# A change to a kernel

A Trainium2 kernel in raw Bass. Each change is traced through the code before it is run; then its result is given, and at the end why.

## The inputs

The reference program's inputs, by name, type and shape:

~~~text
x: float32 [16, 128, 1024]
ctx_4096: float32 [16, 128, 1024]
g_xattn: float32 [1]
g_ffn: float32 [1]
L0_xattn_weight: float32 [128, 128, 3]
L0_ffn_gate_w: float32 [1024, 8]
L0_ffn_up_w: float32 [1024, 2048]
L0_ffn_down_w: float32 [2048, 1024]
L0_ffn_fc1_w: float32 [1024, 512]
L0_ffn_fc2_w: float32 [512, 1024]
L0_ffn_expert_w: float32 [512, 512]
L0_ffn_ln_gamma: float32 [1024]
L0_ffn_ln_beta: float32 [1024]
~~~

## The kernel

This version passes the check below. Parts that the changes do not touch are left out, as marked.

~~~python
from contextlib import ExitStack
import concourse.bass as bass
from concourse import mybir
ALU = mybir.AluOpType
ACT = mybir.ActivationFunctionType
AX = mybir.AxisListType
F32 = mybir.dt.float32
F16 = mybir.dt.float16
BF16 = mybir.dt.bfloat16
I32 = mybir.dt.int32
RMAX = bass.bass_isa.ReduceOp.max
RADD = bass.bass_isa.ReduceOp.add
P = 128
LN_EPS = 1e-5
COS_EPS = 1e-8
LOG_ACT = 10
# ... lines 17 to 21 left out
def flamingo_block(nc, x, ctx, g_xattn, g_ffn, w_xattn, w_gate, w_up, w_down, w_fc1, w_fc2,
                   w_expert, ln_gamma, ln_beta, out):
    B, C, T = x.shape
    INT = w_up.shape[1]
# ... lines 26 to 28 left out
    IT = INT // P
    LT = LAT // P
    BB = 4
    NB = B // BB
    TOK = BB * C
    UT = LT + IT
    HALF = T // 2
    G = 3
    NR = 4
    CH = T // 32
    UIN = 16
    with ExitStack() as es:
        def sb(name, shape, dt):
            return es.enter_context(nc.sbuf_tensor(name, shape, dt))
        def ps(name, shape):
            return es.enter_context(nc.psum_tensor(name, shape, F32))
# ... lines 45 to 51 stand in the diff
        up_raw = big[:, :].rearrange("p (k i) -> p k i", k=KB)
        dn = big[:, :].bitcast(F16).rearrange("p (c s h) -> p c s h", c=IT, s=2)
# ... lines 54 to 56 left out
        w2 = w2_raw[:, :, :].bitcast(F16).rearrange("p l (s h) -> p l s h", s=2)
        gate = sb("gate", [P, KB, 2 * NE], F16)
# ... lines 59 to 71 left out
        gam = lgb[:, LT * TOK:LT * TOK + T]
        bet = lgb[:, LT * TOK + T:]
        ring_f = sb("ring", [P, NR, T], F32)
        ring = ring_f[:, :, :].bitcast(F16).rearrange("p r (s k i) -> p r s k i", s=2, k=KB)
        wx_raw = ring_f[:, 3, 0:G * P]
        gate_raw = ring_f[:, 3, G * P:G * P + KB * NE].rearrange("p (k e) -> p k e", k=KB)
# ... lines 78 to 80 left out
        work = sb("work", [P, 2, T], F32)
        hi_tmp = work[:, 1, :].bitcast(F16).rearrange("p (b h) -> p b h", b=2)
        y = sb("y", [P, T], F32)
# ... lines 84 to 98 stand in the diff
        x_buf = [work[:, 0, :], work[:, 1, :], x_tail[:, 0, :], x_tail[:, 1, :]]
        prod_first = [w2_raw[:, 2, :], w2_raw[:, 3, :]]
# ... lines 101 to 126 left out
        rs = sb("rs", [P, 3, 2], F32)
        LX, L1, LY = range(3)
# ... lines 129 to 131 left out
        rs_x = sb("rs_x", [P, 2, BB], F32)
# ... lines 133 to 146 left out
        e_in, f2_in, f1_in, gb_in = sem("e_in"), sem("f2_in"), sem("f1_in"), sem("gb_in")
        upraw_in = [sem(f"upraw_in{k}") for k in range(KB)]
        dnraw_in = [sem(f"dnraw_in{k}") for k in range(IT)]
        x_in = [sem(f"x_in{k}") for k in range(2)]
# ... lines 151 to 153 left out
        u_in = [sem(f"u_in{k}") for k in range(2)]
        shift_out = sem("shift_out")
        sim_in = [sem(f"sim_in{k}") for k in range(2)]
        fc1_out = [sem(f"fc1_out{k}") for k in range(LT)]
        ring_in = [sem(f"ring_in{k}") for k in range(NR)]
        stg_out = [sem(f"stg_out{k}") for k in range(NR)]
        simrow_out, edge_out = sem("simrow_out"), sem("edge_out")
        out_done = sem("out_done")
# ... lines 162 to 174 left out
        dn_rdy = [sem(f"dn_rdy{k}") for k in range(2)]
        prod1, prod0 = sem("prod1"), sem("prod0")
        prod_used = sem("prod_used")
        part_rdy = sem("part_rdy")
        pads_rdy = sem("pads_rdy")
        sums_done, s0_rdy, nrm_rdy, simo_rdy = sem("sums_done"), sem("s0_rdy"), sem("nrm_rdy"), sem("simo_rdy")
        first_col_rdy, next_col_done = sem("first_col_rdy"), sem("next_col_done")
        var_rdy = [sem(f"var_rdy{k}") for k in range(3)]
        std_rdy = [sem(f"std_rdy{k}") for k in range(3)]
        rs_rdy = [sem(f"rs_rdy{k}") for k in range(3)]
        f_hi, f_rdy = sem("f_hi"), sem("f_rdy")
        p_done, comb, left_sum = sem("p_done"), sem("comb"), sem("left_sum")
        xn_rdy, tr_done, xt_hi, xt_rdy = sem("xn_rdy"), sem("tr_done"), sem("xt_hi"), sem("xt_rdy")
        home_rdy = sem("home_rdy")
        up_done, up_evac = sem("up_done"), sem("up_evac")
        relu_rdy, sq_hid, h_hi, h_rdy = sem("relu_rdy"), sem("sq_hid"), sem("h_hi"), sem("h_rdy")
        l_hi, l_rdy = sem("l_hi"), sem("l_rdy")
        gate_done, rw_rdy = sem("gate_done"), sem("rw_rdy")
# ... lines 193 to 206 stand in the diff
        SCALE_T = 12
        DN_SPLIT = {12: (0, 2), 13: (2, 4), 14: (4, 6), 15: (6, 8), 16: (8, 9), 17: (9, 10), 18: (10, 11),
# ... lines 209 to 218 stand in the diff
            return lgb[:, LT * TOK + (c - IT + 2) * T:LT * TOK + (c - IT + 3) * T]
        block = es.enter_context(nc.Block())
        @block.sync
        def _(sp):
            def ahead(value):
                return value if isinstance(value, int) else sp.snap(sp.to_reg(value))
# ... lines 225 to 230 stand in the diff
                    sp.wait_ge(prod_used, 2 * q)
                sp.dma_start(scr[0], ctx[bass.ds(q, 1)].rearrange("o p t -> p (o t)"))\
                    .then_inc(ctx_in, 16)
            def store_sims(m):
                sp.wait_ge(simo_rdy, m + 1)
                first = BB * T * m
                sp.dma_start(side_dram[bass.ds(first + 2, BB * T)].rearrange("(c t) -> c t", t=32), simo[:, 0, :])\
                    .then_inc(simrow_out, 16)
                sp.dma_start(self_dram[bass.ds(first, BB * T)].rearrange("(c t) -> c t", t=32), simo[:, 1, :])\
                    .then_inc(simrow_out, 16)
            def store_first_sims():
                sp.wait_ge(simo_rdy, 1)
                sp.dma_start(side_dram[2:2 + BB * T].rearrange("(c t) -> c t", t=P), sums_0[:, 1, 0:P])\
# ... lines 244 to 295 stand in the diff
                sp.wait_ge(edge_out, 16)
                if j >= 2:
# ... lines 298 to 300 left out
                    sp.wait_ge(gate_w_rdy, 1)
                sims_into(j, b)
# ... lines 303 to 310 stand in the diff
                        sp.wait_ge(up_done, UT * n + t - NR + 1)
                    if first and t < LT:
                        sp.wait_ge(fc1_out[t], 16)
                    elif first:
# ... lines 315 to 320 stand in the diff
                            load_ctx(m, 0)
                            sp.wait_ge(home_rdy, BB * m - 1)
                            load_x(m, 0, 0)
                            if not first:
# ... lines 325 to 337 stand in the diff
                .then_inc(g_in, 16)
            sp.dma_start(ctx_first[:, 0, :], ctx[0]).then_inc(ctx_first_in[0], 16)
            load_x(0, 0, 0)
            load_x(0, 1, 1)
# ... lines 342 to 357 left out
            for j in range(2, BB):
                first_unfold(j)
                first_sims(j)
                for k in (UP_ORDER[0:3], UP_ORDER[3:8])[j - 2]:
                    if k == KB - 2:
                        sp.wait_ge(fc1_rdy, LT)
                    if k == 0:
# ... lines 365 to 384 stand in the diff
            def products(m, j):
                q = BB * m + j
# ... lines 387 to 394 stand in the diff
                pool.tensor_tensor(scr[0], scr[0], scr[0], ALU.mult).then_inc(prod0, 1)
# ... lines 396 to 411 stand in the diff
                pool.tensor_tensor(home[:, j, :], work[:, j % 2, :], bet, ALU.add).then_inc(home_rdy, 1)
            def dn_lo(c):
# ... lines 414 to 416 left out
                pool.tensor_tensor(dn[:, c, LO, :], dn_raw(c), dn[:, c, HI, :], ALU.subtract)\
                    .then_inc(dn_rdy[1], 1)
# ... lines 419 to 441 left out
            pool.drain().then_inc(pads_rdy, 1)
# ... lines 443 to 450 left out
            for j in range(BB):
                pool.wait_ge(f_hi, j + 1)
                pool.tensor_tensor(fp[j][:, 1, 1:T + 1], scr[j % 2], fp[j][:, 0, 1:T + 1], ALU.subtract)\
                    .then_inc(f_rdy, 1)
# ... lines 455 to 460 left out
            def keep_first(j):
# ... lines 462 to 464 left out
                pool.tensor_scalar(home[:, j, :], x_buf[j], 1.0, 1.0, ALU.mult, ALU.mult)\
                    .then_inc(home_rdy, 1)
# ... lines 467 to 476 left out
            def up_half(n, first=False):
                for j in range(BB):
# ... lines 479 to 481 left out
                            .then_inc(amax_all, 1)
# ... lines 483 to 494 stand in the diff
                    pool.tensor_scalar(bet, bet, th[:, 1:2], 1.0, ALU.mult, ALU.mult)
                    pool.drain()
                    for k in range(BB):
                        pool.tensor_tensor(home[:, k, :], home[:, k, :], bet, ALU.add)
            def down_half(n, phase_a):
                for j in range(BB if phase_a else BB - 1):
                    finish(n, j)
                    if phase_a:
                        keep(n + 1, j)
            up_half(0, first=True)
            down_half(0, True)
            with pool.Fori(1, NB - 1) as n:
                up_half(n)
                down_half(n, True)
            down_half(NB - 1, False)
        @block.scalar
        def _(act):
            def std(k, q):
                act.wait_ge(var_rdy[k], q + 1)
                act.activation(sd[:, k, 1:2], sd[:, k, 0:1], ACT.Sqrt).then_inc(std_rdy[k], 1)
# ... lines 515 to 539 stand in the diff
                act.wait_ge(rs_rdy[L1], q + 1)
                act.activation(scr[j % 2 if first else 0], x_buf[j] if first else work[:, j % 2, :],
                               ACT.Identity, bias=rs[:, L1, 1:2], scale=rs[:, L1, 0:1]).then_inc(xn_rdy, 1)
            def xt_his(m, j, h):
                bank = first_turn_bank(j, h) if isinstance(m, int) and m == 0 else psP[:, h, :]
                act.wait_ge(tr_done, 2 * (BB * m + j) + h + 1)
                act.activation(xT[:, 4 * h:4 * h + 4, 0, P * j:P * j + P],
                               bank.rearrange("p (k t) -> p k t", k=4), ACT.Copy).then_inc(xt_hi, 1)
            def finish(n, j):
                q = BB * n + j
                std(LY, q)
# ... lines 551 to 559 stand in the diff
                    act.wait_ge(out_done, 16 * (BB * n + j))
                act.activation(y[:, :], psS[:, :], ACT.Copy, scale=c_s).then_inc(s_evac, 1)
            def up_half(n, phase_a, first=False):
                m = n + 1
                for t in range(UT):
                    if first and t < NR:
                        for it in range(NR * t, NR * t + NR):
# ... lines 567 to 571 left out
                    if first and t == LT + 8:
                        for k in range(NR):
                            act.wait_ge(stg_out[k], 16 * (IT // NR))
                    act.wait_ge(up_done, UT * n + t + 1)
# ... lines 576 to 579 left out
                    else:
                        i = IT * n + t - LT
                        buf = hbuf[:, t % 2, :]
                        if t >= LT + 2:
                            act.wait_ge(h_rdy, i - 1)
                        act.activation(buf, bank, ACT.Relu, scale=2.0 ** HID_SHIFT).then_inc(relu_rdy, 1)
                        act.wait_ge(sq_hid, i + 1)
# ... lines 587 to 594 stand in the diff
                        for l in range(*W2_SPLIT.get(t, (0, 0))):
# ... lines 596 to 611 left out
            def dn_split_hi(c):
                act.wait_ge(scale_rdy, 5)
                if c >= 2:
                    act.wait_ge(dn_rdy[c % 2], c // 2)
                act.activation(dn[:, c, HI, :], dn_raw(c), ACT.Copy, scale=wsc[:, WDN:WDN + 1])\
                    .then_inc(dn_hi, 1)
            def tile_hi(it):
                act.wait_ge(scale_rdy, 3)
                if it >= NR:
                    act.wait_ge(stg_out[it % NR], 16 * (it // NR))
                act.activation(staging[:, it % NR, 0, :, :], up_raw[:, :, P * it:P * it + P], ACT.Copy,
                               scale=wsc[:, WUP:WUP + 1]).then_inc(stg_hi, 1)
            def tile_out(it):
                act.wait_ge(stg_rdy, it + 1)
                act.dma_start(pair_dram[LT + it], staging[:, it % NR].rearrange("p s k i -> p (s k i)"))\
                    .then_inc(stg_out[it % NR], 16)
# ... lines 628 to 652 stand in the diff
                        yh = y[:, HALF * h:HALF * h + HALF]
                        act.activation(yh, yh, ACT.Identity, bias=rs[:, LY, 1:2], scale=rs[:, LY, 0:1])\
                            .then_inc(nrm_half, 1)
                    for h in range(2):
                        act.wait_ge(fin_half, h + 1)
                        act.dma_start(out[B - 1][:, HALF * h:HALF * h + HALF], y[:, HALF * h:HALF * h + HALF])\
                            .then_inc(out_done, 16)
            def up_squares(k):
# ... lines 661 to 664 left out
                elif n == 1:
                    act.wait_ge(u_in[0], UIN)
                act.activation(squares[n % 2], up_raw[:, k, :], ACT.Square).then_inc(sq_rdy, 1)
            def w2_evac(l):
                act.wait_ge(w2_done, l + 1)
                if l == 2:
                    act.wait_ge(part_rdy, 1)
# ... lines 672 to 682 left out
            ctx_squares(0)
# ... lines 684 to 694 stand in the diff
                act.wait_ge(eT_done, k + 1)
                act.activation(ET[:, k, :], up_bank[k], ACT.Copy).then_inc(eT_rdy, 1)
            act.wait_ge(scale_rdy, 1)
            act.wait_ge(wxT_done, 1)
            act.activation(wx[:, :, 0, :], psM[:, 0:G * P].rearrange("p (g o) -> p g o", g=G), ACT.Copy,
                           scale=wsc[:, WX:WX + 1]).then_inc(wx_hi, 1)
            act.activation(gate[:, :, 0:NE], gate_raw, ACT.Copy, scale=wsc[:, WG:WG + 1]).then_inc(gate_hi, 1)
# ... lines 702 to 705 left out
            act.wait_ge(part_rdy, 1)
            for t in range(LT):
                act.activation(fc1_staging[:, t, 0], fc1_raw[:, :, P * t:P * t + P], ACT.Copy,
                               scale=wsc[:, WF1:WF1 + 1]).then_inc(fc1_hi, 1)
# ... lines 710 to 730 left out
            act.wait_ge(tr_done, 2 * BB)
            act.wait_ge(rs_rdy[L1], BB)
            for b in range(2):
                act.wait_ge(u_in[b], 2 * UIN)
            act.wait_ge(home_rdy, BB)
# ... lines 736 to 743 left out
        def _(dve):
            def half_stats(k, src, h):
                dve.bn_stats(st[:, k, h, :], src[:, HALF * h:HALF * h + HALF])
            def stats(k, src, mvk, sdk, halves=(0, 1)):
# ... lines 748 to 752 left out
                dve.tensor_scalar(sdk[:, 0:1], mvk[:, 1:2], LN_EPS, None, ALU.add).then_inc(var_rdy[k], 1)
# ... lines 754 to 767 left out
            def normalise(k, q, src, scale, halves=(0, 1)):
                stats(k, src, mv[:, k, :], sd[:, k, :], halves)
                scale_bias(k, q, scale, mv[:, k, :], sd[:, k, :], rs[:, k, :])
            def sum_products(m, j, which):
                first = isinstance(m, int) and m == 0
                q = BB * m + j
                if which == 1:
                    dve.wait_ge(prod1, q + 1)
                    if j == 0 and not (isinstance(m, int) and m <= 1):
                        dve.wait_ge(out_done, 16 * BB * (m - 1))
                    src = prod_first[j % 2] if first else sides_a[:, 0:T]
                else:
                    dve.wait_ge(prod0, q + 1)
                    src = ctx_first[:, j, :] if first else scr[0]
                dve.transpose(y[:, :], src).then_inc(prod_used, 1)
                dve.drain()
                dve.tensor_reduce(part[:, which, CH * j:CH * j + CH],
                                  y[:, :].rearrange("p (c a) -> p c a", a=32), AX.X, ALU.add)
                if which == 0 and j == BB - 1:
                    dve.drain().then_inc(part_rdy, 1)
                else:
                    dve.drain()
            def cosines(m):
# ... lines 791 to 810 left out
                if not (isinstance(m, int) and m == 0):
                    dve.wait_ge(simrow_out, 32 * m)
# ... lines 813 to 815 left out
            def first_cosines():
# ... lines 817 to 820 left out
                dve.drain().then_inc(part_rdy, 1)
# ... lines 822 to 839 left out
                dve.reciprocal(nt_0[:, :, 0:P], nt_0[:, :, 0:P])
# ... lines 841 to 850 stand in the diff
                    dve.scalar_tensor_tensor(out=fc1_staging[:, t, 1], in0=fc1_raw[:, :, P * t:P * t + P],
                                             scalar=wsc[:, WF1:WF1 + 1], in1=fc1_staging[:, t, 0],
                                             op0=ALU.mult, op1=ALU.subtract).then_inc(fc1_rdy, 1)
            def combine(m, j):
                first = isinstance(m, int) and m == 0
                q = BB * m + j
                xr = x_buf[j] if first else work[:, j % 2, :]
                b = j % 2 if first else 0
                if first:
# ... lines 860 to 865 stand in the diff
                    xh = xr[:, t0:t0 + HALF]
                    left, right = scr[b][:, 0:HALF], scr[b][:, HALF:T]
# ... lines 868 to 886 left out
                    half_stats(L1, xr, h)
                    if first and j == 0 and h == 0:
# ... lines 889 to 896 stand in the diff
                    for h in range(2):
                        dve.bn_stats(st_x[:, j, h, :], x_buf[j][:, HALF * h:HALF * h + HALF])
# ... lines 899 to 904 left out
                dve.drain().then_inc(var_rdy[LX], BB)
                dve.wait_ge(std_rdy[LX], BB)
# ... lines 907 to 919 left out
                dve.drain().then_inc(rs_rdy[LX], BB)
            def xt_los(m, j, halves=(0, 1)):
                for h in halves:
                    bank = first_turn_bank(j, h) if isinstance(m, int) and m == 0 else psP[:, h, :]
                    dve.wait_ge(xt_hi, 2 * (BB * m + j) + h + 1)
                    dst = xT[:, 4 * h:4 * h + 4, :, P * j:P * j + P]
                    dve.tensor_tensor(dst[:, :, 1, :], bank.rearrange("p (k t) -> p k t", k=4),
                                      dst[:, :, 0, :], ALU.subtract).then_inc(xt_rdy, 1)
# ... lines 928 to 936 left out
            def take_r(n, j):
                q = BB * n + j
                dve.wait_ge(r_done, q + 1)
                dve.wait_ge(s_evac, q + 1)
                dve.scalar_tensor_tensor(out=y[:, :], in0=psR[:, :], scalar=rw[:, j:j + 1], in1=y[:, :],
                                         op0=ALU.mult, op1=ALU.add).then_inc(r_evac, 1)
            def y_stats(n, j):
                dve.drain()
                normalise(LY, BB * n + j, y, 1.0)
# ... lines 946 to 964 left out
            def dn_lo(c):
                dve.wait_ge(dn_hi, c + 1)
                dve.scalar_tensor_tensor(out=dn[:, c, LO, :], in0=dn_raw(c), scalar=wsc[:, WDN:WDN + 1],
                                         in1=dn[:, c, HI, :], op0=ALU.mult, op1=ALU.subtract)\
                    .then_inc(dn_rdy[0], 1)
            def tile_lo(it):
                dve.wait_ge(stg_hi, it + 1)
                dve.scalar_tensor_tensor(out=staging[:, it % NR, 1, :, :], in0=up_raw[:, :, P * it:P * it + P],
                                         scalar=wsc[:, WUP:WUP + 1], in1=staging[:, it % NR, 0, :, :],
                                         op0=ALU.mult, op1=ALU.subtract).then_inc(stg_rdy, 1)
# ... lines 975 to 977 left out
            def norm_scale(k, turn):
                dve.wait_ge(amax_all, turn)
                pow2(k, k + 1, amr[:, k:k + 1], 2.0 ** -24, 63.5)
            def up_half(n, phase_a, first=False):
                m = n + 1
                for t in range(UT):
# ... lines 984 to 987 left out
                    if t < LT:
                        dve.wait_ge(l_hi, LT * n + t + 1)
                        dve.scalar_tensor_tensor(out=lat[:, t, 1, :], in0=bank, scalar=2.0 ** LAT_SHIFT,
                                                 in1=lat[:, t, 0, :], op0=ALU.mult, op1=ALU.subtract)\
                            .then_inc(up_evac, 1)
                    else:
                        i = IT * n + t - LT
                        dve.wait_ge(relu_rdy, i + 1)
                        dve.scalar_tensor_tensor(out=hbuf[:, t % 2, :], in0=bank, scalar=0.0,
                                                 in1=hbuf[:, t % 2, :], op0=ALU.max, op1=ALU.mult)
# ... lines 998 to 1013 stand in the diff
                    if first and t == SCALE_T:
# ... lines 1015 to 1025 left out
                                dn_lo(c)
                routing(n)
# ... lines 1028 to 1053 stand in the diff
                for h in range(2):
                    yh = y[:, HALF * h:HALF * h + HALF]
# ... lines 1056 to 1080 left out
            dve.scalar_tensor_tensor(out=wx[:, :, 1, :], in0=psM[:, 0:G * P].rearrange("p (g o) -> p g o", g=G),
                                     scalar=wsc[:, WX:WX + 1], in1=wx[:, :, 0, :], op0=ALU.mult,
                                     op1=ALU.subtract).then_inc(wx_rdy, 1)
# ... lines 1084 to 1117 left out
        def _(pe):
# ... lines 1119 to 1135 left out
            def xattn(m, j, h):
                first = isinstance(m, int) and m == 0
                q = BB * m + j
                b = j % 2 if first else 0
                if h == 1:
                    pe.wait_ge(comb, 2 * q + 1)
                elif first:
                    pe.wait_ge(u_in[b], UIN * (j // 2 + 1))
                    if j == 0:
                        pe.wait_ge(wx_rdy, 1)
                        pe.wait_ge(s0_rdy, 1)
                    if j > 0:
                        pe.wait_ge(comb, 2 * j)
                else:
                    pe.wait_ge(u_in[0], UIN * (q - 1))
                    pe.wait_ge(xt_rdy, 2 * q)
                t0 = HALF * h
                for g in range(G):
                    for n, (w, v) in enumerate(((0, 0), (0, 1), (1, 0))):
                        mm = pe.matmul(psP[:, g, :], wx[:, g, w, :], U[b][:, g, v, t0:t0 + HALF],
                                       start=(n == 0), stop=(n == 2))
                mm.then_inc(p_done, 1)
            def turn(m, j):
                pe.wait_ge(xn_rdy, BB * m + j + 1)
                for h in range(2):
                    for k in range(4):
                        mm = pe.transpose(psP[:, h, P * k:P * k + P],
                                          scr[0][:, P * (4 * h + k):P * (4 * h + k) + P], ident[:, :])
                    mm.then_inc(tr_done, 1)
            def turn_first(j, h):
# ... lines 1166 to 1173 left out
                mm.then_inc(tr_done, 1)
            def up_half(n, phase_a):
                m = n + 1
                pe.wait_ge(xt_rdy, 2 * BB * m)
                for t in range(UT):
                    pe.wait_ge(ring_in[t % NR], 16 * (n * (UT // NR) + t // NR + 1))
                    if t >= NR:
                        pe.wait_ge(up_evac, UT * n + t - NR + 1)
# ... lines 1182 to 1188 left out
                    mm.then_inc(up_done, 1)
# ... lines 1190 to 1203 left out
            def shared(j, i0, i1, first=False):
                for i in range(i0, i1):
                    if first:
                        pe.wait_ge(dn_rdy[i % 2], i // 2 + 1)
                    for a, b in ((0, HI), (0, LO), (1, HI)):
                        for h in range(2):
                            mm = pe.matmul(psS[:, HALF * h:HALF * h + HALF], hT[:, i, a, P * j:P * j + P],
                                           dn[:, i, b, HALF * h:HALF * h + HALF],
                                           start=(i == 0 and a == 0 and b == HI),
                                           stop=(i == IT - 1 and a == 1))
                return mm
# ... lines 1215 to 1223 left out
            def down_half(n, phase_a, first=False):
                m = n + 1
                for j in range(BB):
                    q = BB * n + j
                    if j == 0:
                        pe.wait_ge(up_evac, UT * (n + 1) - 2)
                        pe.wait_ge(h_rdy, IT * (n + 1) - 2)
                        if first:
# ... lines 1232 to 1247 stand in the diff
                        pe.wait_ge(up_evac, UT * (n + 1))
                    if not phase_a and j == BB - 1:
                        for h in range(2):
# ... lines 1251 to 1257 stand in the diff
            for j in range(BB):
                first_sums(j)
            pe.drain().then_inc(sums_done, 1)
            pe.wait_ge(small_in, 32)
            for g in range(G):
# ... lines 1263 to 1318 left out
            up_half(NB - 1, False)
            down_half(NB - 1, False)
_INS = ["x", "ctx_4096", "g_xattn", "g_ffn", "L0_xattn_weight", "L0_ffn_gate_w", "L0_ffn_up_w",
        "L0_ffn_down_w", "L0_ffn_fc1_w", "L0_ffn_fc2_w", "L0_ffn_expert_w", "L0_ffn_ln_gamma",
        "L0_ffn_ln_beta"]
def kernel(**inputs):
# ... lines 1325 to 1331 stand in the diff
        arrays[f"in_{name}"] = a
        args.append(nc.dram_tensor(f"in_{name}", a.shape, mybir.dt.from_np(a.dtype), kind="ExternalInput").ap())
    out = nc.dram_tensor("out_rows", tuple(inputs["x"].shape), F32, kind="ExternalOutput").ap()
# ... lines 1335 to 1337 left out
~~~

## The check

Each version is built for the chip and then run in the instruction-level simulator with its race detector on. The run must end, and the outputs must be finite and agree with the reference within bounds. A version can fail by a data race, a semaphore race, a deadlock, NaN or inf, wrong values, a read of memory that it has not written, or a refusal by the build. The simulator fills memory that was never written with NaN and refuses most reads of bytes that still belong to an earlier tile.

## Change 1, to the kernel above

~~~diff
--- before.py
+++ after.py
@@ -45,7 +45,7 @@
         def sem(name):
             return es.enter_context(nc.semaphore(name))
         pair_dram = nc.dram_tensor("pair_scratch", (UT, P, 2 * KB * P), F16, kind="Internal").ap()
-        shift_dram = nc.dram_tensor("shift_scratch", (2, P, G, 2, T), F16, kind="Internal").ap()
+        shift_dram = nc.dram_tensor("shift_scratch", (BB, P, G, 2, T), F16, kind="Internal").ap()
         side_dram = nc.dram_tensor("side_scratch", (B * T + 2,), F32, kind="Internal").ap()
         self_dram = nc.dram_tensor("self_scratch", (B * T,), F32, kind="Internal").ap()
         big = sb("big", [P, IT * T], F32)
@@ -84,15 +84,17 @@
         scr_a = sb("scr", [P, T], F32)
         sides_a = sb("sides", [P, T + 2], F32)
         side_a = sb("sim_side", [P, T + 2], F32)
+        u_buf = sb("u_buf", [P, G, T], F32)
+        f_pair = sb("f_pair", [P, T + 2], F32)
         squares = [y[:, :].bitcast(BF16), sides_a[:, 0:T].bitcast(BF16)]
         hbuf = side_a[:, 0:1024].rearrange("p (b t) -> p b t", b=2)
         def as_pairs(buf):
             return buf.bitcast(F16).rearrange("p (s t) -> p s t", s=2)
         spare = [hid[:, 2 * T + (T + 2) * k:2 * T + (T + 2) * (k + 1)] for k in range(5)]
         scr = [scr_a[:, :], spare[3][:, 0:T]]
-        fp = [as_pairs(b) for b in (sides_a[:, :], spare[2], spare[0], spare[1])]
-        fp_flat = [b.bitcast(F16) for b in (sides_a[:, :], spare[2], spare[0], spare[1])]
-        U = [ring_f[:, 0:G, :].bitcast(F16).rearrange("p g (s t) -> p g s t", s=2),
+        fp = [as_pairs(b) for b in (f_pair[:, :], spare[2], spare[0], spare[1])]
+        fp_flat = [b.bitcast(F16) for b in (f_pair[:, :], spare[2], spare[0], spare[1])]
+        U = [u_buf[:, :, :].bitcast(F16).rearrange("p g (s t) -> p g s t", s=2),
              lgb[:, 0:G * T].bitcast(F16).rearrange("p (g s t) -> p g s t", g=G, s=2)]
         sim_side = [side_a[:, :], spare[4]]
         sim_self = [ring_f[:, 3, :], bet]
@@ -193,14 +195,12 @@
         s_done, r_done, s_evac, r_evac = sem("s_done"), sem("r_done"), sem("s_evac"), sem("r_evac")
         y_nrm, y_fin = sem("y_nrm"), sem("y_fin")
         r_half, nrm_half, fin_half = sem("r_half"), sem("nrm_half"), sem("fin_half")
-        SIM_T = 2
         UP_ORDER = [2, 3, 4, 5, 6, 7, 0, 1]
         UP_SQ = ((), (), (4, 5), (0, 1))
         UP_SQ_MID = ((), (2, 3), (6, 7), ())
         W2_SQ = ((0, 1, 2), (3,), (), ())
         W2_WITH = ((2,), (3,), (), ())
         SUMS_T = 16
-        LNX_T = 18
         W2_SPLIT = {4: (0, 2), 5: (2, 4)}
         DN_LOAD = {4: (0, 2), 5: (2, 5), 6: (5, 8), 7: (8, 11), 8: (11, 14), 9: (14, 16)}
         DN_SQUARE = {t + 2: c for t, c in DN_LOAD.items()}
@@ -209,10 +209,17 @@
                     19: (11, 12)}
         DN_LATE = range(12, IT)
         SIM_STEP = 3
-        S_CUTS = (9, 12)
-        S_CUTS_0, S_CUTS_00 = (10, 13), (12, 14)
-        def sim_tile(first, j):
-            return NR + SIM_STEP * j if first else SIM_T + 4 * j
+        TURN, FIRST_HALF, SECOND_HALF = range(3)
+        IN_SHARED = ({2: FIRST_HALF, 12: SECOND_HALF}, {3: TURN, 7: FIRST_HALF, 11: SECOND_HALF},
+                     {3: TURN, 7: FIRST_HALF, 11: SECOND_HALF}, {2: TURN, 5: FIRST_HALF, 8: SECOND_HALF})
+        IN_FIRST_SHARED = {10: FIRST_HALF, 14: SECOND_HALF}
+        def sim_tile(j):
+            return NR + SIM_STEP * j
+        def f_tile(j):
+            return sim_tile(j) + 2
+        def x_loads(m, j):
+            per_slot = (BB + 2, 2)[j % 2]
+            return 16 * (1 + per_slot * (m - 1) + (BB if j % 2 == 0 else 0) + j // 2 + 1)
         def dn_raw(c):
             if c < IT - 2:
                 return big[:, (c + 2) * T:(c + 3) * T]
@@ -225,6 +232,10 @@
             def load_x(m, j, slot):
                 sp.dma_start(work[:, slot, :], x[bass.ds(BB * m + j, 1)].rearrange("o p t -> p (o t)"))\
                     .then_inc(x_in[slot], 16)
+            def store_out(n, j):
+                sp.wait_ge(y_fin, ahead(BB * n + j + 1))
+                sp.dma_start(out[bass.ds(BB * n + j, 1)].rearrange("o p t -> p (o t)"), y[:, :])\
+                    .then_inc(out_done, 16)
             def load_ctx(m, j):
                 q = BB * m + j
                 if j > 0:
@@ -244,52 +255,52 @@
                     .then_inc(simrow_out, 16)
                 sp.dma_start(self_dram[0:BB * T].rearrange("(c t) -> c t", t=P), sums_0[:, 0, 0:P])\
                     .then_inc(simrow_out, 16)
-            def shifts_out(j):
+            def shifts_out(slot, buf):
                 for k in range(G):
-                    sp.dma_start(shift_dram[j % 2][:, k], fp[j][:, :, k:k + T]).then_inc(shift_out, 16)
-            def unfold_into(j):
-                rows = shift_dram[j % 2].rearrange("c k s t -> (c k) s t").rearrange("(g p) s t -> p g s t", p=P)
-                sp.dma_start(U[j % 2], rows).then_inc(u_in[j % 2], 16)
+                    sp.dma_start(shift_dram[slot][:, k], fp[buf][:, :, k:k + T]).then_inc(shift_out, 16)
+            def f_out(m, j):
+                sp.wait_ge(f_rdy, ahead(BB * m + j + 1))
+                shifts_out(j, 0)
+                load_x(m, (j + 1) % BB, 0)
+            def unfold_into(slot, b):
+                rows = shift_dram[slot].rearrange("c k s t -> (c k) s t").rearrange("(g p) s t -> p g s t", p=P)
+                sp.dma_start(U[b], rows).then_inc(u_in[b], 16)
             def sims_into(q, b):
                 side = side_dram[bass.ds(q * T + 1, T + 1)].rearrange("(a t) -> a t", a=1)
                 same = self_dram[bass.ds(q * T, T)].rearrange("(a t) -> a t", a=1)
                 sp.dma_start(sim_side[b][:, 0:T + 1], side.broadcast_to([P, T + 1])).then_inc(sim_in[b], 16)
                 sp.dma_start(sim_self[b], same.broadcast_to([P, T])).then_inc(sim_in[b], 16)
+            def first_unfolded(m):
+                sp.wait_ge(shift_out, ahead(16 * G * BB * (m + 1)))
+                unfold_into(0, 0)
+            def first_sims_of(m):
+                sp.wait_ge(simrow_out, ahead(32 * (m + 1)))
+                sp.wait_ge(h_rdy, ahead(IT * m))
+                sp.wait_ge(up_done, ahead(UT * m))
+                sims_into(BB * m, 0)
             def phase_a_loads(m, j):
                 q = BB * m + j
-                f_count, pad_count, shifted = ahead(q + 1), ahead(m + 1), ahead(16 * G * (q + 1))
-                used = ahead(2 * q if j > 0 else UT * m)
-                rows, combined, hidden = ahead(32 * (m + 1)), ahead(q), ahead(IT * m)
-                sp.wait_ge(f_rdy, f_count)
-                sp.wait_ge(pads_rdy, pad_count)
-                shifts_out(0)
-                sp.wait_ge(shift_out, shifted)
-                if j > 0:
-                    sp.wait_ge(p_done, used)
-                else:
-                    sp.wait_ge(up_done, used)
-                unfold_into(0)
-                sp.wait_ge(simrow_out, rows)
-                if j > 0:
-                    sp.wait_ge(var_rdy[L1], combined)
-                else:
-                    sp.wait_ge(h_rdy, hidden)
+                used, combined, kept = ahead(2 * q), ahead(q), ahead(q)
+                sp.wait_ge(p_done, used)
+                unfold_into(j, 0)
+                sp.wait_ge(var_rdy[L1], combined)
                 sims_into(q, 0)
-                if 1 <= j < BB - 1:
-                    sp.wait_ge(home_rdy, BB * m + j)
+                store_out(m - 1, j - 1)
+                if j < BB - 1:
+                    sp.wait_ge(home_rdy, kept)
                     load_x(m, j + 1, (j + 1) % 2)
             def first_unfold(j):
                 sp.wait_ge(f_rdy, j + 1)
                 sp.wait_ge(pads_rdy, 1)
                 if j >= 2:
                     sp.wait_ge(u_in[j % 2], UIN * (j // 2))
-                shifts_out(j)
+                shifts_out(j, j)
                 sp.wait_ge(shift_out, 16 * G * (j + 1))
                 if j >= 2:
                     sp.wait_ge(p_done, 2 * (j - 1))
                 if j == 1:
                     sp.wait_ge(eT_done, LT)
-                unfold_into(j)
+                unfold_into(j, j % 2)
             def first_sims(j):
                 b = j % 2
                 sp.wait_ge(simrow_out, 32)
@@ -303,8 +314,8 @@
             def up_half(n, phase_a, first=False):
                 m = n + 1
                 for t in range(UT):
-                    if t == 0:
-                        sp.wait_ge(p_done, 2 * BB * m)
+                    if t == 0 and not first:
+                        sp.wait_ge(up_done, UT * n)
                     if t == G:
                         sp.wait_ge(rs_rdy[L1], BB * m)
                     if t >= NR:
@@ -315,6 +326,8 @@
                         sp.wait_ge(stg_out[t % NR], 16 * ((t - LT) // NR + 1))
                     sp.dma_start(ring_f[:, t % NR, :].bitcast(F16), pair_dram[t])\
                         .then_inc(ring_in[t % NR], 16)
+                    if t == NR - 1 and not first:
+                        store_out(n - 1, BB - 1)
                     if phase_a:
                         if t == NR - 1:
                             sp.wait_ge(tr_done, 2 * BB * m)
@@ -325,13 +338,34 @@
                                 sp.wait_ge(home_rdy, BB * m)
                                 load_x(m, 1, 1)
                         for j in range(1, BB):
-                            if t == sim_tile(first, j) + (2 if first else 3):
+                            if t == sim_tile(j) + 2:
                                 load_ctx(m, j)
+                        for j in range(BB - 1):
+                            if t == f_tile(j) + 5:
+                                f_out(m, j)
                 if phase_a:
+                    f_out(m, BB - 1)
                     store_sims(m)
                     if first:
                         sp.wait_ge(dn_sq, IT)
                         load_x(m, 1, 1)
+                    first_unfolded(m)
+            def down_half(n, phase_a, first=False):
+                m = n + 1
+                if phase_a:
+                    first_sims_of(m)
+                if first:
+                    for k in range(2):
+                        sp.wait_ge(dn_rdy[k], IT // 2)
+                    sp.dma_start(gam, ln_gamma.rearrange("(a h) -> a h", a=1).broadcast_to([P, T]))\
+                        .then_inc(gb_in, 16)
+                    sp.dma_start(bet, ln_beta.rearrange("(a h) -> a h", a=1).broadcast_to([P, T]))\
+                        .then_inc(gb_in, 16)
+                for j in range(1, BB):
+                    if phase_a:
+                        phase_a_loads(m, j)
+                    else:
+                        store_out(n, j - 1)
             sp.dma_start(g_col[:, 0:1], g_xattn.rearrange("(a b) -> a b", a=1).broadcast_to([P, 1]))\
                 .then_inc(g_in, 16)
             sp.dma_start(g_col[:, 1:2], g_ffn.rearrange("(a b) -> a b", a=1).broadcast_to([P, 1]))\
@@ -365,20 +399,12 @@
                         sp.wait_ge(w2_done, LT)
                     sp.dma_start(up_raw[:, k, :], w_up[k * P:(k + 1) * P, :]).then_inc(upraw_in[k], 16)
             up_half(0, True, first=True)
-            for j in range(BB):
-                phase_a_loads(1, j)
-                if j == 0:
-                    for k in range(2):
-                        sp.wait_ge(dn_rdy[k], IT // 2)
-                    sp.dma_start(gam, ln_gamma.rearrange("(a h) -> a h", a=1).broadcast_to([P, T]))\
-                        .then_inc(gb_in, 16)
-                    sp.dma_start(bet, ln_beta.rearrange("(a h) -> a h", a=1).broadcast_to([P, T]))\
-                        .then_inc(gb_in, 16)
+            down_half(0, True, first=True)
             with sp.Fori(1, NB - 1) as n:
                 up_half(n, True)
-                for j in range(BB):
-                    phase_a_loads(n + 1, j)
+                down_half(n, True)
             up_half(NB - 1, False)
+            down_half(NB - 1, False)
             sp.wait_ge(out_done, 16 * (B + 1))
         @block.gpsimd
         def _(pool):
@@ -387,8 +413,6 @@
                 pool.wait_ge(ctx_in, 16 * (q - BB + 1))
                 if j > 0:
                     pool.wait_ge(prod_used, 2 * q - 1)
-                else:
-                    pool.wait_ge(u_in[0], UIN * (q - 2))
                 pool.tensor_tensor(sides_a[:, 0:T - 1], scr[0][:, 0:T - 1], scr[0][:, 1:T], ALU.mult)
                 pool.memset(sides_a[:, T - 1:T], 0.0)
                 pool.drain().then_inc(prod1, 1)
@@ -396,16 +420,16 @@
             def pad(b):
                 for c0, c1 in ((0, 1), (T + 1, T + 3), (2 * T + 3, 2 * T + 4)):
                     pool.tensor_tensor(fp_flat[b][:, c0:c1], zeros[:, 0:c1 - c0], zeros[:, 0:c1 - c0], ALU.add)
-            def pads(m):
-                pool.wait_ge(part_rdy, m + 1)
-                pad(0)
-                pool.drain().then_inc(pads_rdy, 1)
             def finish(n, j):
                 pool.wait_ge(y_nrm, BB * n + j + 1)
                 pool.tensor_tensor(y[:, :], y[:, :], gam, ALU.mult)
                 pool.drain()
                 pool.tensor_tensor(y[:, :], y[:, :], home[:, j, :], ALU.add)
                 pool.drain().then_inc(y_fin, 1)
+            def f_lo(m, j):
+                pool.wait_ge(f_hi, BB * m + j + 1)
+                pool.tensor_tensor(fp[0][:, 1, 1:T + 1], work[:, 0, :], fp[0][:, 0, 1:T + 1], ALU.subtract)\
+                    .then_inc(f_rdy, 1)
             def keep(m, j):
                 pool.wait_ge(rs_rdy[L1], BB * m + j + 1)
                 pool.wait_ge(xn_rdy, BB * m + j + 1)
@@ -483,12 +507,14 @@
                     products(n + 1, j)
                     if first and j == 0:
                         move_w2()
+                    if j > 0:
+                        f_lo(n + 1, j - 1)
                 if first:
-                    for c in range(1, 4, 2):
+                    for c in range(1, 8, 2):
                         dn_lo(c)
-                pads(n + 1)
+                f_lo(n + 1, BB - 1)
                 if first:
-                    for c in range(5, IT, 2):
+                    for c in range(9, IT, 2):
                         dn_lo(c)
                     pool.wait_ge(gb_in, 32)
                     pool.tensor_scalar(gam, gam, th[:, 1:2], 1.0, ALU.mult, ALU.mult)
@@ -515,25 +541,22 @@
             def norms(m):
                 act.wait_ge(s0_rdy, m + 1)
                 act.activation(nrm[:, 0:33], sums[:, 0:33], ACT.Sqrt).then_inc(nrm_rdy, 1)
+            def first_f_pairs(j):
+                b = j % 2
+                act.wait_ge(rs_rdy[LX], j + 1)
+                act.wait_ge(pads_rdy, 1)
+                if j >= 2:
+                    act.wait_ge(f_rdy, j - 1)
+                act.activation(scr[b], x_buf[j], ACT.Identity, bias=rs_x[:, 1, j:j + 1], scale=rs_x[:, 0, j:j + 1])
+                act.drain()
+                act.activation(fp[j][:, 0, 1:T + 1], scr[b], ACT.Copy).then_inc(f_hi, 1)
             def f_pairs(m, j):
-                first = isinstance(m, int) and m == 0
                 q = BB * m + j
-                b = j % 2 if first else 0
                 act.wait_ge(rs_rdy[LX], q + 1)
-                if first:
-                    act.wait_ge(pads_rdy, 1)
-                    if j >= 2:
-                        act.wait_ge(f_rdy, j - 1)
-                else:
-                    act.wait_ge(part_rdy, m + 1)
-                    if j > 0:
-                        act.wait_ge(tr_done, 2 * q)
-                        act.wait_ge(u_in[0], UIN * (q - 2))
-                act.activation(scr[b], x_buf[j] if first else work[:, j % 2, :], ACT.Identity,
-                               bias=rs[:, LX, 1:2] if not first else rs_x[:, 1, j:j + 1],
-                               scale=rs[:, LX, 0:1] if not first else rs_x[:, 0, j:j + 1])
+                act.wait_ge(shift_out, 16 * G * q)
+                act.activation(work[:, 0, :], work[:, 0, :], ACT.Identity, bias=rs[:, LX, 1:2], scale=rs[:, LX, 0:1])
                 act.drain()
-                act.activation(fp[j if first else 0][:, 0, 1:T + 1], scr[b], ACT.Copy).then_inc(f_hi, 1)
+                act.activation(fp[0][:, 0, 1:T + 1], work[:, 0, :], ACT.Copy).then_inc(f_hi, 1)
             def x1_normal(m, j):
                 first = isinstance(m, int) and m == 0
                 q = BB * m + j
@@ -551,9 +574,6 @@
                 act.wait_ge(rs_rdy[LY], q + 1)
                 act.activation(y[:, :], y[:, :], ACT.Identity, bias=rs[:, LY, 1:2],
                                scale=rs[:, LY, 0:1]).then_inc(y_nrm, 1)
-                act.wait_ge(y_fin, q + 1)
-                act.dma_start(out[bass.ds(q, 1)].rearrange("o p t -> p (o t)"), y[:, :])\
-                    .then_inc(out_done, 16)
             def take_s(n, j, phase_a):
                 act.wait_ge(s_done, BB * n + j + 1)
                 if not (isinstance(n, int) and BB * n + j == 0):
@@ -587,8 +607,11 @@
                         act.activation(hT[:, t - LT, 0, :], buf, ACT.Copy).then_inc(h_hi, 1)
                     if phase_a and t == SUMS_T + 1:
                         norms(m)
-                    if phase_a and t == LNX_T:
-                        std(LX, BB * m)
+                    for j in range(BB if phase_a else 0):
+                        if t == f_tile(j):
+                            std(LX, BB * m + j)
+                        if t == f_tile(j) + 1:
+                            f_pairs(m, j)
                     if first:
                         for c in range(*DN_LOAD.get(t, (0, 0))):
                             act.dma_start(dn_raw(c), w_down[P * c:P * c + P, :]).then_inc(dnraw_in[c], 16)
@@ -628,25 +651,22 @@
             def down_half(n, phase_a, first=False):
                 m = n + 1
                 for j in range(BB):
-                    if phase_a:
-                        f_pairs(m, j)
                     if first and j == 0:
                         for c in DN_LATE:
                             dn_split_hi(c)
-                    if j > 0:
-                        finish(n, j - 1)
                     if phase_a:
                         std(L1, BB * m + j)
                         x1_normal(m, j)
-                        if j < BB - 1:
-                            std(LX, BB * m + j + 1)
                     take_s(n, j, phase_a)
-                    if phase_a:
+                    if phase_a and j == BB - 1:
                         for h in range(2):
                             xt_his(m, j, h)
-                if phase_a:
-                    finish(n, BB - 1)
-                else:
+                    if phase_a or j < BB - 1:
+                        finish(n, j)
+                    if phase_a and j < BB - 1:
+                        for h in range(2):
+                            xt_his(m, j, h)
+                if not phase_a:
                     std(LY, B - 1)
                     act.wait_ge(rs_rdy[LY], B)
                     for h in range(2):
@@ -684,11 +704,11 @@
             act.wait_ge(var_rdy[LX], BB)
             act.activation(sd_x[:, 1, :], sd_x[:, 0, :], ACT.Sqrt).then_inc(std_rdy[LX], BB)
             ctx_squares(1)
-            f_pairs(0, 0)
+            first_f_pairs(0)
             ctx_squares(2)
             ctx_squares(3)
             for j in range(1, BB):
-                f_pairs(0, j)
+                first_f_pairs(j)
             act.wait_ge(s0_rdy, 1)
             act.activation(nrm_0[:, 0:P + 1], sums_0[:, 0, 0:P + 1], ACT.Sqrt).then_inc(nrm_rdy, 1)
             for k in range(LT):
@@ -841,10 +861,6 @@
                 dve.drain()
                 dve.tensor_tensor(sums_0[:, :, 0:P], sums_0[:, :, 0:P], nt_0[:, :, 0:P], ALU.mult)
                 dve.drain().then_inc(simo_rdy, 1)
-            def f_los(m, j):
-                dve.wait_ge(f_hi, BB * m + j + 1)
-                dve.tensor_tensor(fp[0][:, 1, 1:T + 1], scr[0], fp[0][:, 0, 1:T + 1], ALU.subtract)\
-                    .then_inc(f_rdy, 1)
             def fc1_los():
                 for t in range(LT):
                     dve.wait_ge(fc1_hi, t + 1)
@@ -860,6 +876,9 @@
                     dve.wait_ge(sim_in[b], 32 * (j // 2 + 1))
                 else:
                     dve.wait_ge(sim_in[0], 32 * (q - 1))
+                    dve.wait_ge(x_in[j % 2], x_loads(m, j))
+                    if j > 0:
+                        dve.wait_ge(tr_done, 2 * q)
                 for h in range(2):
                     t0 = HALF * h
                     dve.wait_ge(p_done, 2 * q + h + 1)
@@ -889,8 +908,10 @@
                         fc1_los()
                 normalise(L1, q, xr, 2.0 ** LOG_ACT, ())
             def x_stats(m, j):
-                dve.wait_ge(x_in[j % 2], (2 * m + j // 2) * 16)
-                normalise(LX, BB * m + j, work[:, j % 2, :], 2.0 ** LOG_ACT)
+                dve.wait_ge(x_in[0], 16 * (1 + (BB + 2) * (m - 1) + j + 1))
+                if j > 0:
+                    dve.wait_ge(f_hi, BB * m + j)
+                normalise(LX, BB * m + j, work[:, 0, :], 2.0 ** LOG_ACT)
             def x_stats_first():
                 for j in range(BB):
                     dve.wait_ge(x_in[j] if j < 2 else x_tail_in[j - 2], 16)
@@ -998,16 +1019,17 @@
                         dve.drain().then_inc(up_evac, 1)
                         dve.drain().then_inc(sq_hid, 1)
                     for j in range(BB if phase_a else 0):
-                        if t in (sim_tile(first, j), sim_tile(first, j) + 1):
-                            sum_products(m, j, 1 if t == sim_tile(first, j) else 0)
+                        if t in (sim_tile(j), sim_tile(j) + 1):
+                            sum_products(m, j, 1 if t == sim_tile(j) else 0)
                     if t >= LT:
                         dve.wait_ge(h_hi, i + 1)
                         dve.tensor_tensor(hT[:, t - LT, 1, :], hbuf[:, t % 2, :], hT[:, t - LT, 0, :],
                                           ALU.subtract).then_inc(h_rdy, 1)
                     if phase_a and t == SUMS_T + 1:
                         cosines(m)
-                    if phase_a and t == LNX_T:
-                        x_stats(m, 0)
+                    for j in range(BB if phase_a else 0):
+                        if t == f_tile(j):
+                            x_stats(m, j)
                     if first and t == SCALE_T - 1:
                         dve.wait_ge(dn_sq, IT)
                         norm_sum(WDN, LT, LT + IT)
@@ -1028,26 +1050,21 @@
             def down_half(n, phase_a, first=False):
                 m = n + 1
                 for j in range(BB):
-                    if phase_a:
-                        f_los(m, j)
                     if first and j == 0:
                         for c in DN_LATE:
                             if c % 2 == 0:
                                 dn_lo(c)
-                    if j > 0:
-                        y_stats(n, j - 1)
                     if phase_a:
                         combine(m, j)
-                        if j < BB - 1:
-                            x_stats(m, j + 1)
-                    if phase_a:
+                    if phase_a and j == BB - 1:
                         xt_los(m, j)
-                    if phase_a or j < BB - 1:
-                        take_r(n, j)
-                    else:
+                    if not phase_a and j == BB - 1:
                         last_rows()
-                if phase_a:
-                    y_stats(n, BB - 1)
+                        continue
+                    take_r(n, j)
+                    y_stats(n, j)
+                    if phase_a and j < BB - 1:
+                        xt_los(m, j)
             def last_rows():
                 j = BB - 1
                 dve.wait_ge(s_evac, B)
@@ -1232,16 +1249,21 @@
                             pe.wait_ge(w2_rdy, LT)
                     else:
                         pe.wait_ge(s_evac, q)
-                    cuts = S_CUTS if j > 0 else (S_CUTS_00 if first else S_CUTS_0)
-                    shared(j, 0, cuts[0], first and j == 0)
-                    if phase_a:
-                        xattn(m, j, 0)
-                    shared(j, *cuts, first and j == 0)
-                    if phase_a:
-                        xattn(m, j, 1)
+                    done = 0
+                    inside = IN_FIRST_SHARED if first and j == 0 else IN_SHARED[j]
+                    for cut in sorted(inside) if phase_a else ():
+                        shared(j, done, cut, first and j == 0)
+                        done = cut
+                        if inside[cut] == TURN:
+                            turn(m, j - 1)
+                        else:
+                            xattn(m, j, 0 if inside[cut] == FIRST_HALF else 1)
+                    if j == 0 and done < IT - 2:
+                        shared(j, done, IT - 2, first)
+                        done = IT - 2
                     if j == 0:
                         pe.wait_ge(h_rdy, IT * (n + 1))
-                    shared(j, cuts[1], IT, first and j == 0).then_inc(s_done, 1)
+                    shared(j, done, IT, first and j == 0).then_inc(s_done, 1)
                     if j > 0:
                         pe.wait_ge(r_evac, q)
                     else:
@@ -1251,7 +1273,7 @@
                             routed(j, 0, LT, (h,)).then_inc(r_half, 1)
                         continue
                     routed(j, 0, LT - 1)
-                    if phase_a:
+                    if phase_a and j == BB - 1:
                         turn(m, j)
                     routed(j, LT - 1, LT).then_inc(r_done, 1)
             pe.wait_ge(const_rdy, 1)
@@ -1325,7 +1347,7 @@
     import numpy as np
     import concourse.bacc as bacc
     from concourse.bass_utils import run_bass_kernel_spmd as run
-    nc = bacc.Bacc("TRN2", target_bir_lowering=False, num_devices=1)
+    nc = bacc.Bacc("TRN2", target_bir_lowering=False, num_devices=1, dynamic_dma_scratch_size=1024)
     arrays, args = {}, []
     for name in _INS:
         a = np.ascontiguousarray(inputs[name])
~~~

### Trace

1. Hunks in order.
- `shift_dram` grows from 2 to `BB` slots.
- New SBUF `u_buf` and `f_pair`; `fp[0]` leaves `sides_a`, `U[0]` leaves the ring.
- New cut and tile tables, `f_tile` and `x_loads`.
- Sync: `store_out`, `f_out`, `first_unfolded`, `first_sims_of`, a shorter `phase_a_loads`, a new ring wait, and `down_half`.
- Pool: a `u_in` wait and `pads` go, `f_lo` arrives, the `dn_lo` ranges change.
- ACT: `f_pairs` works in place on `work[:, 0, :]`, its output DMA goes, and `down_half` is reordered.
- DVE: `f_los` goes, `combine` gains waits, `x_stats` runs per row in `up_half`, and `down_half` is reordered.
- PE: new cuts and turns. Builder: scratch size 1024.

2. Space. With T=1024 (`HALF` is one 512-column bank), `u_buf` takes 12288 bytes and `f_pair` 4104, 16392 together. The Trainium skill gives a 16 KiB descriptor carveout; 1024 frees 15360. Net growth is 1032 bytes, small. The printed pool code issues no DMA that would need the rings. The total cannot be formed, since several tensors are hidden.

3. Are the pads in `f_pair` written? The first phase waits `pads_rdy` 1 before `shifts_out(0, 0)`, so `pad(0)` must cover buffer 0; the `pad` calls are hidden. Columns 0, T+1..T+2 and 2T+3 lie within 2T+4 halves. Later writers touch only 1:T+1, and `products` now overwrites `sides_a`, not this pair. One padding suffices.

4. Slot 0 loads of `work`. Phase 0 gives 1. Each m adds the load at t=3, four from `f_out`, and one from `phase_a_loads(m, 1)`: 6, equal to `BB + 2`. For m=1, `x_stats` waits for 2, 3, 4, 5 times 16; the fourth `f_out` reloads row 0 as load 6. `x_loads(1,0)` is 16*6 and `x_loads(1,2)` 16*7. For m=2, `x_stats` row 0 wants 8, which is 7+1. Slot 1 gets one load plus two per m: `x_loads(1,1)`=32, `x_loads(1,3)`=48. All match.

5. Could a slot-0 reload overtake a reader? `f_out` waits `f_rdy`, raised by `f_lo` after `f_hi`, after `rs_rdy[LX]`. The stats, the in-place ACT work and the pool read are finished. In `down_half`, load (m,2) waits `home_rdy` 4m+1; `keep` itself waits `xn_rdy`. Closed.

6. `fp[0]` reuse. `f_pairs` waits `shift_out` 48*q: at q=4 that is 192, the first phase's twelve DMAs; at q=7, 336. The next three shifts are issued only after that wait, via `f_hi` and `f_rdy`, so increments do not mix. `x_stats` waits `f_hi` 4m+j, for j > 0, before rewriting `rs[:, LX]`.

7. Does `up_half` deadlock? `f_tile` is 6, 9, 12, 15, while `f_out` runs at sync t=11, 14, 17 and after the loop. DVE at t=9 needs the load from sync t=11, which needs `up_done` 8 and `f_rdy` of row 0. The pool reaches `f_lo(0)` after `products(1)`, whose context load is at t=9. PE tile 7 needs evacuations only through tile 3. For t=12, sync t=14 needs tile 10; for t=15, sync t=17 needs tile 13. Both are independent of the blocked step.

8. First-round weight split. ACT c=3 at t=13 needs pool `dn_lo(1)`, which follows `products(1,3)` and `f_lo(1,2)`. That context load is sync t=15, needing tile 11, and `f_pairs(1,2)` precedes the split at t=13. c=9 at t=17 needs `dn_lo(7)`, placed before `f_lo(1,3)`. c=11 at t=19 needs `dn_lo(9)`, after `f_lo(1,3)`, whose `f_hi` comes at ACT t=16. No cycle.

9. `down_half`, j=0 to 1. PE issues the `xattn` halves at cuts 2 and 12, completes shared and routed, then `turn(m,0)` at cut 3 of j=1. DVE does `combine`, `take_r`, `y_stats`, `xt_los`; ACT does `x1_normal`, `take_s`, `finish`, `xt_his`. `xattn(m,1,0)` at cut 7 waits `xt_rdy` 2q, so psP is free. `combine(m,1)` waits `tr_done` 2q before writing `scr`. At j=3 both sides place the xt work to match `turn(m,3)` before `r_done`. First-round cuts 10 and 14 leave `done`=14, so the tail is 14..16.

10. Output DMAs. `take_s(n,1)` wants `out_done` 16*(4n+1), supplied by `store_out(n,0)` in `phase_a_loads(m,1)`, which waits `y_fin`. Row 3 is stored at the next t=3, before `sum_products(m,0,1)` waits 16*4*(m-1). At the end, B-1 whole rows and two halves give 16*(B+1). Closed.

11. Ring and U. Slots 0 to 2 wait `up_done` UT*n; slot 3 still waits `rs_rdy[L1]` after the sims. `first_sims_of` waits `up_done` and `h_rdy` before reusing slot 3 and `side_a`. `u_in[0]` at q=4 wants 3*16: two from the first phase, plus `first_unfolded`. Each unfold in `phase_a_loads` waits both `p_done` halves. A DRAM slot is rewritten only after the following `up_half` has begun, past its `xattn`.

12. PSUM. Removing DVE's `f_los` drops an implied order of `routing(n)` before `xattn(m,0,0)`. Would gate logits share psP? The gate bank lines are hidden; the printed declarations do not show a conflict. The sums are ordered through `simo_rdy` before `first_unfolded`.

13. Counts, waits and order close. The riskiest new access is the in-place f value in `work[:, 0, :]` with its reloads, closed by `f_rdy` in `f_out` and the `x_loads` count. Residual doubt lies in the hidden gate bank, hidden ring aliases and the total space. The forecast is a pass.

Verdict before the run: it passes the check (chance of passing: 75 in 100).

### Result

The version passed the check. It also gave the right result on a Trainium2 chip.

## Why change 1 passed

A near version deadlocked:

~~~text
DeadlockException: Deadlock detected!
simulate(): machine quiescent with 44 timeline(s) still parked — deadlock:
  core 0 I-1376: parked on SemWait { wait: SyncWait { sync_type: semaphore, id: 188, ant_name: Some("dn_rdy1"), wait_mode: sem_ge_imm, wait_value: Some(3), wait_reg: None }, receive_overhead_ns: 8 }
  core 0 I-218: parked on SemWait { wait: SyncWait { sync_type: semaphore, id: 210, ant_name: Some("f_rdy"), wait_mode: sem_ge_imm, wait_value: Some(8), wait_reg: None }, receive_overhead_ns: 0 }
[cut]
~~~

From that version to this one:

~~~diff
--- before.py
+++ after.py
@@ -511,9 +511,9 @@
                         f_lo(n + 1, j - 1)
                 if first:
-                    for c in range(1, 4, 2):
+                    for c in range(1, 8, 2):
                         dn_lo(c)
                 f_lo(n + 1, BB - 1)
                 if first:
-                    for c in range(5, IT, 2):
+                    for c in range(9, IT, 2):
                         dn_lo(c)
                     pool.wait_ge(gb_in, 32)
~~~

The tightest place is the first-turn split of the down weights, which shares ACT and Pool with the new f work. `DN_SPLIT` has ACT split c=6 and 7 at t=15, and c=7 waits `act.wait_ge(dn_rdy[c % 2], c // 2)`, which is `dn_rdy1` >= 3. Pool's third odd `dn_lo` is c=5. ACT runs `f_pairs(1, 3)` only at `f_tile(3) + 1` = 16, and that raises the eighth `f_hi`, on which Pool's `f_lo(n + 1, BB - 1)` waits.

The near version ran only c=1 and 3 before that `f_lo`. Pool waited for `f_hi` 8, ACT stood at t=15 waiting for `dn_lo(5)`, and neither could move. Its message fits: one wait on `dn_rdy1` for 3 (likely ACT's c=7 split) and one on `f_rdy` for 8 (likely sync in `f_out(1, 3)`, starved by the missing `f_lo`).

Here `for c in range(1, 8, 2)` does c=1, 3, 5 and 7 first. They need `dn_hi` only through c=7, issued by t=15. ACT reaches t=16, and c=9 at t=17 finds `dn_rdy1` at 4. c=11 at t=19 needs `dn_lo(9)`, by which time `f_hi` 8 has come.

The rule comes from the code: each engine takes its stream in order, so Pool must not wait for an ACT step that lies behind an ACT wait on later Pool work.

The trace in hindsight. Step 8 decided it: it put `dn_lo(7)` before `f_lo(1,3)` and the eighth `f_hi` at t=16, the exact order the near version broke. It did not try c=7 at t=15, the tightest wait, and step 13 ranked the in-place f value as the riskier place. Step 8's "`f_pairs(1,2)` precedes the split at t=13" rests on the left-out place of the split in the tile loop; step 3's `pad(0)` call and step 12's gate bank are left out too. The pass settles these, and the space total, for the build and the simulator; the right result on the chip is a separate observation.

To carry over. When work is moved into a tile loop that two in-order engines share, list for each tile what each engine waits on, and check that no wait on one stands ahead of the work that the other needs to reach its own increment.
